# Chunked delta-rule attention plus ternary FFN block: the recurrence remainder now lives in a persistent SBUF tile shared by setup and both branches

A Trainium2 kernel in Tile, reviewed for correctness before it was run.

## The reference

~~~python
import numpy as np
import jax
import jax.numpy as jnp
def _softmax(x, axis=-1):
    return jax.nn.softmax(x, axis=axis)
def _gelu(x):
    return jax.nn.gelu(x, approximate=True)
def _silu(x):
    return jax.nn.silu(x)
def _sigmoid(x):
    return jax.nn.sigmoid(x)
def _layernorm(x, axis=-1, eps=1e-05):
    m = jnp.mean(x, axis=axis, keepdims=True)
    v = jnp.var(x, axis=axis, keepdims=True)
    return (x - m) / jnp.sqrt(v + eps)
def _scatter_add(tgt, idx, src, axis=0):
    return tgt.at[idx].add(src)
def _segment_sum(src, seg, n):
    return jax.ops.segment_sum(src, seg, n)
kernel_name = 'mk_adaln_d1_jaxref_r4_69b49a'
def setup_inputs(seed: int=0):
    np.random.seed(seed)
    _w = jnp.asarray
    def _L0_attn_setup():
        import jax, jax.numpy as jnp
        import numpy as np
        D_MODEL = 256
        HEAD_DIM = 64
        CHUNK = 64
        N_HEADS = D_MODEL // HEAD_DIM
        MEM_ALPHA = 0.03
        def _forward(out, Ww, Wr, decay, log_alpha):
            B, T, D = out.shape
            H, d, C = (N_HEADS, HEAD_DIM, CHUNK)
            x = out.astype(jnp.float32)
            gamma = jax.nn.sigmoid(decay)
            log_gamma = jnp.log(gamma)
            v = (x @ Ww.T).reshape(B, T, H, d).transpose(0, 2, 1, 3)
            xh = x.reshape(B, T, H, d)
            rk = xh / jnp.maximum(jnp.linalg.norm(xh, axis=-1, keepdims=True), 1e-12)
            rk = rk.transpose(0, 2, 1, 3)
            wk = jnp.concatenate([jnp.zeros((B, H, 1, d), jnp.float32), rk[:, :, :-1]], axis=2)
            BH = B * H
            gamma_bh = jnp.tile(gamma, B)
            log_gamma_bh = jnp.tile(log_gamma, B)
            v = v.reshape(BH, T, d)
            rk = rk.reshape(BH, T, d)
            wk = wk.reshape(BH, T, d)
            pad = -T % C
            if pad:
                z = ((0, 0), (0, pad), (0, 0))
                v, rk, wk = (jnp.pad(v, z), jnp.pad(rk, z), jnp.pad(wk, z))
            T_pad = T + pad
            N = T_pad // C
            v = v.reshape(BH, N, C, d)
            rk = rk.reshape(BH, N, C, d)
            wk = wk.reshape(BH, N, C, d)
            p = jnp.arange(C)
            diffs = jnp.maximum(p[:, None] - p[None, :], 0).astype(jnp.float32)
            L = jnp.tril(jnp.exp(diffs * log_gamma_bh[:, None, None]))
            strict = jnp.tril(jnp.ones((C, C), bool), -1)
            A0 = -jnp.where(strict, jnp.einsum('bnid,bnjd->bnij', wk, wk) * L[:, None], 0.0)
            eye = jnp.eye(C, dtype=jnp.float32)
            A = jnp.linalg.inv(eye - A0)
            gp = gamma_bh[:, None, None] ** p[None, :, None]
            gp_tail = gamma_bh[:, None, None] ** (C - 1 - p)[None, :, None]
            gamma_C = (gamma_bh ** C)[:, None, None]
            intra = jnp.where(strict, jnp.einsum('bnid,bnjd->bnij', rk, wk) * L[:, None], 0.0)
            rk_g = rk * gp[:, None]
            wk_g = (wk * gp_tail[:, None]).transpose(0, 1, 3, 2)
            def step(S, inp):
                A_i, v_i, wk_i, rkg_i, wkg_i, intra_i = inp
                v_corr = A_i @ v_i
                wk_corr = A_i @ wk_i
                v_new = v_corr - wk_corr @ S
                o_i = rkg_i @ S + intra_i @ v_new
                S = gamma_C * S + wkg_i @ v_new
                return (S, o_i)
            mv = lambda a: jnp.moveaxis(a, 1, 0)
            S0 = jnp.zeros((BH, d, d), jnp.float32)
            _, o = jax.lax.scan(step, S0, (mv(A), mv(v), mv(wk), mv(rk_g), mv(wk_g), mv(intra)))
            o = jnp.moveaxis(o, 0, 1).reshape(B, H, T_pad, d)
            alpha = jnp.exp(log_alpha)[None, :, None, None]
            o = (alpha * o).transpose(0, 2, 1, 3).reshape(B, T_pad, D)[:, :T]
            return out + (o @ Wr.T).astype(out.dtype)
        key = jax.random.key(seed)
        k0, k1, k2 = jax.random.split(key, 3)
        B, T = (2, 2048)
        out = jax.random.normal(k0, (B, T, D_MODEL), jnp.float32)
        Ww = jax.random.normal(k1, (D_MODEL, D_MODEL), jnp.float32) * 0.02
        Wr = jax.random.normal(k2, (D_MODEL, D_MODEL), jnp.float32) * 0.02
        decay = jnp.full((N_HEADS,), 4.6, jnp.float32)
        log_alpha = jnp.log(jnp.full((N_HEADS,), MEM_ALPHA, jnp.float32))
        return {'out': out, 'Ww': Ww, 'Wr': Wr, 'decay': decay, 'log_alpha': log_alpha}
    _L0_attn_in = _L0_attn_setup()
    def _L0_ffn_setup():
        import jax, jax.numpy as jnp
        import numpy as np
        D_IN, D_HID = (256, 1024)
        def _ternary(key, shape):
            return jax.random.randint(key, shape, -1, 2).astype(jnp.float32)
        def _tlin(x, w, s):
            return jnp.einsum('bsi,oi->bso', x, w) * s
        key = jax.random.key(seed)
        ks = jax.random.split(key, 12)
        inv = lambda fan: 1.0 / np.sqrt(fan).astype(np.float32)
        return {'x': jax.random.normal(ks[0], (4, 512, D_IN), dtype=jnp.float32), 'w1_w': _ternary(ks[1], (D_HID, D_IN)), 'w1_s': jax.random.uniform(ks[2], (D_HID,), dtype=jnp.float32) * inv(D_IN), 'w2_w': _ternary(ks[3], (D_HID, D_IN)), 'w2_s': jax.random.uniform(ks[4], (D_HID,), dtype=jnp.float32) * inv(D_IN), 'h1_w': _ternary(ks[5], (D_HID, D_HID)), 'h1_s': jax.random.uniform(ks[6], (D_HID,), dtype=jnp.float32) * inv(D_HID), 'h2_w': _ternary(ks[7], (D_HID, D_HID)), 'h2_s': jax.random.uniform(ks[8], (D_HID,), dtype=jnp.float32) * inv(D_HID), 'w3_w': _ternary(ks[9], (D_IN, D_HID)), 'w3_s': jax.random.uniform(ks[10], (D_IN,), dtype=jnp.float32) * inv(D_HID)}
    _L0_ffn_in = _L0_ffn_setup()
    _L0_c = _w((lambda *s: np.random.randn(*s).astype(np.float32) * 0.05)(4, 256))
    _L0_wmod = _w((lambda *s: np.random.randn(*s).astype(np.float32) * 0.05)(256, 6 * 256) * 256 ** (-0.5))
    _d = {'L0_attn_out': _L0_attn_in['out'], 'L0_attn_Ww': _L0_attn_in['Ww'], 'L0_attn_Wr': _L0_attn_in['Wr'], 'L0_attn_decay': _L0_attn_in['decay'], 'L0_attn_log_alpha': _L0_attn_in['log_alpha'], 'L0_ffn_w1_w': _L0_ffn_in['w1_w'], 'L0_ffn_w1_s': _L0_ffn_in['w1_s'], 'L0_ffn_w2_w': _L0_ffn_in['w2_w'], 'L0_ffn_w2_s': _L0_ffn_in['w2_s'], 'L0_ffn_h1_w': _L0_ffn_in['h1_w'], 'L0_ffn_h1_s': _L0_ffn_in['h1_s'], 'L0_ffn_h2_w': _L0_ffn_in['h2_w'], 'L0_ffn_h2_s': _L0_ffn_in['h2_s'], 'L0_ffn_w3_w': _L0_ffn_in['w3_w'], 'L0_ffn_w3_s': _L0_ffn_in['w3_s'], 'L0_c': _L0_c, 'L0_wmod': _L0_wmod}
    _x0 = _d['L0_attn_out']
    _d['L0_attn_out'] = jax.random.normal(jax.random.fold_in(jax.random.key(seed), 1), (4, 2048, 256), dtype=_x0.dtype)
    del _x0
    return _d
def reference(L0_attn_out, L0_attn_Ww, L0_attn_Wr, L0_attn_decay, L0_attn_log_alpha, L0_ffn_w1_w, L0_ffn_w1_s, L0_ffn_w2_w, L0_ffn_w2_s, L0_ffn_h1_w, L0_ffn_h1_s, L0_ffn_h2_w, L0_ffn_h2_s, L0_ffn_w3_w, L0_ffn_w3_s, L0_c, L0_wmod):
    def _L0_attn_ref(out, Ww, Wr, decay, log_alpha):
        import jax, jax.numpy as jnp
        import numpy as np
        D_MODEL = 256
        HEAD_DIM = 64
        CHUNK = 64
        N_HEADS = D_MODEL // HEAD_DIM
        MEM_ALPHA = 0.03
        def _forward(out, Ww, Wr, decay, log_alpha):
            B, T, D = out.shape
            H, d, C = (N_HEADS, HEAD_DIM, CHUNK)
            x = out.astype(jnp.float32)
            gamma = jax.nn.sigmoid(decay)
            log_gamma = jnp.log(gamma)
            v = (x @ Ww.T).reshape(B, T, H, d).transpose(0, 2, 1, 3)
            xh = x.reshape(B, T, H, d)
            rk = xh / jnp.maximum(jnp.linalg.norm(xh, axis=-1, keepdims=True), 1e-12)
            rk = rk.transpose(0, 2, 1, 3)
            wk = jnp.concatenate([jnp.zeros((B, H, 1, d), jnp.float32), rk[:, :, :-1]], axis=2)
            BH = B * H
            gamma_bh = jnp.tile(gamma, B)
            log_gamma_bh = jnp.tile(log_gamma, B)
            v = v.reshape(BH, T, d)
            rk = rk.reshape(BH, T, d)
            wk = wk.reshape(BH, T, d)
            pad = -T % C
            if pad:
                z = ((0, 0), (0, pad), (0, 0))
                v, rk, wk = (jnp.pad(v, z), jnp.pad(rk, z), jnp.pad(wk, z))
            T_pad = T + pad
            N = T_pad // C
            v = v.reshape(BH, N, C, d)
            rk = rk.reshape(BH, N, C, d)
            wk = wk.reshape(BH, N, C, d)
            p = jnp.arange(C)
            diffs = jnp.maximum(p[:, None] - p[None, :], 0).astype(jnp.float32)
            L = jnp.tril(jnp.exp(diffs * log_gamma_bh[:, None, None]))
            strict = jnp.tril(jnp.ones((C, C), bool), -1)
            A0 = -jnp.where(strict, jnp.einsum('bnid,bnjd->bnij', wk, wk) * L[:, None], 0.0)
            eye = jnp.eye(C, dtype=jnp.float32)
            A = jnp.linalg.inv(eye - A0)
            gp = gamma_bh[:, None, None] ** p[None, :, None]
            gp_tail = gamma_bh[:, None, None] ** (C - 1 - p)[None, :, None]
            gamma_C = (gamma_bh ** C)[:, None, None]
            intra = jnp.where(strict, jnp.einsum('bnid,bnjd->bnij', rk, wk) * L[:, None], 0.0)
            rk_g = rk * gp[:, None]
            wk_g = (wk * gp_tail[:, None]).transpose(0, 1, 3, 2)
            def step(S, inp):
                A_i, v_i, wk_i, rkg_i, wkg_i, intra_i = inp
                v_corr = A_i @ v_i
                wk_corr = A_i @ wk_i
                v_new = v_corr - wk_corr @ S
                o_i = rkg_i @ S + intra_i @ v_new
                S = gamma_C * S + wkg_i @ v_new
                return (S, o_i)
            mv = lambda a: jnp.moveaxis(a, 1, 0)
            S0 = jnp.zeros((BH, d, d), jnp.float32)
            _, o = jax.lax.scan(step, S0, (mv(A), mv(v), mv(wk), mv(rk_g), mv(wk_g), mv(intra)))
            o = jnp.moveaxis(o, 0, 1).reshape(B, H, T_pad, d)
            alpha = jnp.exp(log_alpha)[None, :, None, None]
            o = (alpha * o).transpose(0, 2, 1, 3).reshape(B, T_pad, D)[:, :T]
            return out + (o @ Wr.T).astype(out.dtype)
        return _forward(out, Ww, Wr, decay, log_alpha)
    def _L0_ffn_ref(x, w1_w, w1_s, w2_w, w2_s, h1_w, h1_s, h2_w, h2_s, w3_w, w3_s):
        import jax, jax.numpy as jnp
        import numpy as np
        D_IN, D_HID = (256, 1024)
        def _ternary(key, shape):
            return jax.random.randint(key, shape, -1, 2).astype(jnp.float32)
        def _tlin(x, w, s):
            return jnp.einsum('bsi,oi->bso', x, w) * s
        h = jax.nn.silu(_tlin(x, w1_w, w1_s)) * _tlin(x, w2_w, w2_s)
        h = jax.nn.gelu(_tlin(h, h1_w, h1_s), approximate=False)
        h = jax.nn.gelu(_tlin(h, h2_w, h2_s), approximate=False)
        return _tlin(h, w3_w, w3_s)
    x = L0_attn_out
    mod = (_silu(L0_c) @ L0_wmod).reshape(L0_c.shape[0], 6, 1, -1)
    sa, ca, ga, sb, cb, gb = (mod[:, 0], mod[:, 1], mod[:, 2], mod[:, 3], mod[:, 4], mod[:, 5])
    ga = (2 * (ga >= 0) - 1) * jnp.maximum(jnp.abs(ga), 0.25)
    gb = (2 * (gb >= 0) - 1) * jnp.maximum(jnp.abs(gb), 0.25)
    h = _layernorm(x, axis=-1) * (1 + ca) + sa
    x = x + ga * _L0_attn_ref(h, L0_attn_Ww, L0_attn_Wr, L0_attn_decay, L0_attn_log_alpha)
    h = _layernorm(x, axis=-1) * (1 + cb) + sb
    x = x + gb * _L0_ffn_ref(h, L0_ffn_w1_w, L0_ffn_w1_s, L0_ffn_w2_w, L0_ffn_w2_s, L0_ffn_h1_w, L0_ffn_h1_s, L0_ffn_h2_w, L0_ffn_h2_s, L0_ffn_w3_w, L0_ffn_w3_s)
    return x
_drawn_inputs = setup_inputs
def setup_inputs(seed=0):
    import zlib
    import numpy as np
    out = dict(_drawn_inputs(seed))
    spreads = {'L0_attn_decay': (4.599999904632568, 0.2), 'L0_attn_log_alpha': (-3.5065579414367676, 0.2)}
    factors = {}
    for name, (base, spread) in spreads.items():
        noise = np.random.default_rng([zlib.crc32(name.encode()), seed]).standard_normal(out[name].shape)
        drawn = base * np.exp(spread * noise) if base else spread * noise
        out[name] = jnp.asarray(drawn.astype(out[name].dtype))
    for name, factor in factors.items():
        out[name] = (out[name] * factor).astype(out[name].dtype)
    return out
~~~

## The kernel before

This version deadlocked:

~~~text
DeadlockException: Deadlock detected!
Tile r_834 (needed by I-835, InstTensorTensor from kernel.py::247) is waiting for a slot of tag 'r' (without tag= or offset=, a tile's tag is its name) of pool 'att' (bufs=1); all of that tag's slots are held by r0_429.
Tile tp_994 (needed by I-995, InstMatmult from kernel.py::146) is waiting for a slot of tag 'a2' of pool 'ps2' (bufs=2); all of that tag's slots are held by O_801, R_800.
If the tiles on a line above must be live at the same time, raise bufs= for their tag or give some of them another tag.
  line 576, in kernel: with tile.TileContext(nc) as tc:
~~~

~~~python
from contextlib import ExitStack
import numpy as np
import concourse.bass as bass
import concourse.tile as tile
from concourse import mybir
from concourse._compat import with_exitstack
F32 = mybir.dt.float32
FR = mybir.dt.float32r
BF = mybir.dt.bfloat16
I32 = mybir.dt.int32
AF = mybir.ActivationFunctionType
ALU = mybir.AluOpType
AX = mybir.AxisListType
PSUM = bass.MemoryType.PSUM
DRAM = bass.MemoryType.DRAM
P = 128
C = 64
K = 32
IDENT, UNIT = 0, 128
KEPT = 128 + 8 * K
DIFF, STRICT, PROW, TAIL = (KEPT + n for n in (0, 64, 128, 192))
NCONST = KEPT + 193
def constants():
    i = np.arange(P)
    t = (i % C)[:, None]
    col = np.arange(C)[None, :]
    out = np.zeros((P, NCONST), np.float32)
    out[:, IDENT:IDENT + P] = np.eye(P)
    unit = np.zeros((P, 8, K), np.float32)
    for n in range(8):
        unit[i, n, 4 * n + i // K] = 1.0
    out[:, UNIT:UNIT + 8 * K] = unit.reshape(P, -1)
    out[:, DIFF:DIFF + C] = np.maximum(col - t, 0)
    out[:, STRICT:STRICT + C] = col > t
    out[:, PROW:PROW + C] = np.arange(C)
    out[:, TAIL] = C - 1 - i % C
    return out
def over(ap, dim, n):
    shape = list(ap.shape)
    shape.insert(dim, n)
    return ap.unsqueeze(dim).to_broadcast(shape)
@with_exitstack
def adaln_block_kernel(ctx: ExitStack, tc: tile.TileContext, x_in, ww, wr, decay, log_alpha, w1, w2, h1, h2, w3, scol,
                       s3, c_t, wmod, consts, out):
    nc = tc.nc
    B, T, D = x_in.shape
    H = decay.shape[0]
    HID = w1.shape[1]
    NK, NH = D // P, HID // P
    NS = T // C
    N = B * C
    EPS = 1e-5
    cp = ctx.enter_context(tc.tile_pool(name="const", bufs=1))
    ps2 = ctx.enter_context(tc.tile_pool(name="ps2", bufs=2, space=PSUM))
    ps1 = ctx.enter_context(tc.tile_pool(name="ps1", bufs=1, space=PSUM))
    pf = ctx.enter_context(tc.tile_pool(name="pf", bufs=3, space=PSUM))
    dp = ctx.enter_context(tc.tile_pool(name="dram", bufs=1, space=DRAM))
    kept = cp.tile([P, KEPT], F32, name="kept")
    ident = kept[:, IDENT:IDENT + P]
    unit = kept[:, UNIT:UNIT + 8 * K].rearrange("q (c i) -> q c i", i=K)
    wwT = cp.tile([P, NK, D], F32, name="wwT")
    wrT = cp.tile([P, NK, D], F32, name="wrT")
    sc = cp.tile([P, 4, NH], F32, name="sc")
    LT = cp.tile([P, 4, C], F32, name="LT")
    NLT = cp.tile([P, 4, C], F32, name="NLT")
    gpT = cp.tile([P, 2, C], F32, name="gpT")
    gtail = cp.tile([P, H], F32, name="gtail")
    gC = cp.tile([P, 2], F32, name="gC")
    mod = cp.tile([P, 4, 2, D], F32, name="mod")
    modT = cp.tile([P, 4, B], F32, name="modT")
    half = cp.tile([P, 8], F32, name="half")
    SA, CA, GA, GB = range(4)
    fw1 = cp.tile([P, NK, HID], FR, name="fw1")
    fw2 = cp.tile([P, NK, HID], FR, name="fw2")
    fh1 = cp.tile([P, NH, HID], FR, name="fh1")
    fh2 = cp.tile([P, NH, HID], FR, name="fh2")
    fw3 = cp.tile([P, NH, D], FR, name="fw3")
    flag = cp.tile([1, 1], I32, name="flag")
    ys = [cp.tile([P, 2, D], F32, name=f"y{n}") for n in range(4)]
    rks = [cp.tile([P, 2, D], F32, name=f"rk{n}") for n in range(2)]
    keys = cp.tile([P, 2, 2, 2, C + 1], F32, name="keys")
    v = cp.tile([P, 2, D], F32, name="v")
    rkg = cp.tile([P, 2, 2, 2, C], F32, name="rkg")
    hid = cp.tile([P, 2, D], F32, name="hid")
    wkgs = [cp.tile([P, 2, D], F32, name=f"wkg{n}") for n in range(2)]
    ITs = [cp.tile([P, 8, C], F32, name=f"IT{n}") for n in range(2)]
    NMT = cp.tile([P, 8, C], F32, name="NMT")
    E = cp.tile([P, 8, C], F32, name="E")
    S = cp.tile([P, 2, 4, C], F32, name="S")
    U = cp.tile([P, K, K], F32, name="U")
    Z = cp.tile([P, 8, K], F32, name="Z")
    Dm = cp.tile([P, 8, K], F32, name="Dm")
    d1 = dp.tile([4, 8, K, K], F32, name="d1")
    d2 = dp.tile([K, 4, 8, K], F32, name="d2")
    nc.vector.memset(half, -0.5)
    nc.gpsimd.memset(keys, 0.0)
    nc.gpsimd.memset(S, 0.0)
    nc.gpsimd.memset(E, 0.0)
    nc.gpsimd.memset(wkgs[0], 0.0)
    ap = ctx.enter_context(tc.tile_pool(name="att", bufs=1))
    st = ctx.enter_context(tc.tile_pool(name="stats", bufs=2))
    def flat(t):
        return t.rearrange("q n d -> q (n d)")
    def heads(t):
        return t.rearrange("q n (a d) -> q (n a) d", d=C)
    def load(s):
        for b in range(2):
            nc.sync.dma_start(out=ys[s % 4][C * b:C * b + C],
                              in_=x_in[b::2, s * C:(s + 1) * C, :].rearrange("q t d -> t q d"))
    def moments(x):
        mv = st.tile([P, 2, 2], F32, tag="mv", name="mv")
        for n in range(2):
            bs = st.tile([P, 6], F32, tag="bs", name="bs")
            nc.vector.bn_stats(bs, x[:, n, :])
            nc.vector.bn_aggr(mv[:, n, :], bs)
        rs = st.tile([P, 2], F32, tag="rs", name="rs")
        nc.vector.tensor_scalar(rs, mv[:, :, 1], EPS, None, ALU.add)
        nc.gpsimd.tensor_tensor(rs, rs, half[:, 0:2], ALU.pow)
        return mv, rs
    def local_norms(s):
        x, rk = ys[s % 4], rks[s % 2]
        mv, rs = moments(x)
        for n in range(2):
            nc.vector.scalar_tensor_tensor(hid[:, n, :], x[:, n, :], mv[:, n, 0:1], mod[:, CA, n, :],
                                           ALU.subtract, ALU.mult)
            nc.vector.scalar_tensor_tensor(hid[:, n, :], hid[:, n, :], rs[:, n:n + 1], mod[:, SA, n, :],
                                           ALU.mult, ALU.add)
        sq = ap.tile([P, 2, D], F32, tag="tmp", name="sq")
        nc.scalar.activation(sq, hid, AF.Square)
        rn = st.tile([P, 8], F32, tag="rn", name="rn")
        nc.vector.tensor_reduce(rn, heads(sq), AX.X, ALU.add)
        nc.vector.tensor_scalar(rn, rn, 1e-24, None, ALU.max)
        nc.gpsimd.tensor_tensor(rn, rn, half, ALU.pow)
        nc.gpsimd.tensor_tensor(heads(rk), heads(hid), over(rn, 2, C), ALU.mult)
    def local_residual(s):
        x = ys[s % 4]
        t = ap.tile([P, 2, D], F32, tag="tmp", name="gh")
        nc.gpsimd.tensor_tensor(t, hid, mod[:, GA], ALU.mult)
        nc.gpsimd.tensor_tensor(x, x, t, ALU.add)
    def local_keys(s, first=False):
        rk, wkg = rks[s % 2], wkgs[s % 2]
        tp = ps2.tile([P, 2, 2, 2, P], F32, tag="a2", name="tp")
        for a, src in enumerate((hid, rk)):
            for p in range(2):
                for n in range(2):
                    nc.tensor.transpose(tp[:, a, p, n, :], src[:, n, p * P:(p + 1) * P], ident)
        hT = ap.tile([P, 2, 2, P], F32, tag="hT", name="hT")
        nc.scalar.copy(hT, tp[:, 0])
        k4 = keys.rearrange("q p n b t -> q (p n b) t")
        if s > 0:
            nc.vector.tensor_copy(k4[:, :, 0:1], k4[:, :, C:C + 1])
        nc.scalar.copy(k4[:, :, 1:C + 1], tp[:, 1].rearrange("q p n (b t) -> q (p n b) t", t=C))
        nc.gpsimd.tensor_tensor(rkg.rearrange("q p n b t -> q p (n b) t"),
                                keys.rearrange("q p n b t -> q p (n b) t")[:, :, :, 1:C + 1], over(gpT, 2, 4), ALU.mult)
        for b in range(2):
            if s > 0:
                nc.sync.dma_start(out=wkg[C * b:C * b + 1], in_=rks[(s - 1) % 2][C * b + C - 1:C * b + C])
            nc.sync.dma_start(out=wkg[C * b + 1:C * b + C], in_=rk[C * b:C * b + C - 1])
        nc.gpsimd.tensor_tensor(wkg.rearrange("q n (a d) -> q n a d", d=C), wkg.rearrange("q n (a d) -> q n a d", d=C),
                                over(over(gtail, 1, 2), 3, C), ALU.mult)
        if not first:
            local_residual(s)
        return hT
    def local_values(s, hT):
        vp = ps1.tile([P, 2, D], F32, tag="a1", name="vp")
        for n in range(2):
            for k in range(NK):
                nc.tensor.matmul(vp[:, n, :], lhsT=hT[:, k, n, :], rhs=wwT[:, k, :], start=k == 0, stop=k == NK - 1)
        nc.scalar.copy(v, vp)
    def local_keys_values(s):
        local_values(s, local_keys(s))
    def local_grams(s):
        IT = ITs[s % 2]
        G = ps2.tile([P, 2, 2, 256], F32, tag="a2", name="G")
        for p in range(2):
            for n in range(2):
                for h in range(2):
                    r = slice(C * h, C * h + C)
                    for b in range(2):
                        nc.tensor.matmul(G[C * b:C * b + C, h, p, n * (C + 1):(n + 1) * (C + 1)],
                                         lhsT=keys[r, p, n, b, 0:C], rhs=keys[r, p, n, b, :], start=True, stop=True)
        g4 = G.rearrange("q h p m -> q (h p) m")[:, :, 0:2 * (C + 1)].rearrange("q a (n t) -> q a n t", t=C + 1)
        nc.vector.tensor_tensor(NMT.rearrange("q (a n) t -> q a n t", n=2), g4[:, :, :, 0:C], over(NLT, 2, 2), ALU.mult)
        nc.vector.tensor_tensor(IT.rearrange("q (a n) t -> q a n t", n=2), g4[:, :, :, 1:C + 1], over(LT, 2, 2),
                                ALU.mult)
        for b in range(2):
            for k in range(2):
                r = slice(C * b + K * k, C * b + K * k + K)
                nc.sync.dma_start(out=d1[2 * b + k].rearrange("u j i -> j u i"), in_=NMT[r, :, K * k:K * k + K])
        for g in range(4):
            nc.sync.dma_start(out=U[K * g:K * g + K], in_=d1.rearrange("x u j i -> (x u) j i"))
        nc.gpsimd.tensor_scalar(Z, unit, 1.0, None, ALU.mult)
    def local_inverse(s, j0, j1):
        for j in range(j0, j1):
            n, w = j // 4 + 1, K - 1 - j
            t = ap.tile([P, 8, K], F32, tag="zt", name="zt")
            nc.vector.tensor_tensor(t[:, 0:n, 0:w], Z[:, 0:n, j:j + 1].to_broadcast([P, n, w]),
                                    over(U[:, j, j + 1:K], 1, n), ALU.mult)
            nc.vector.tensor_tensor(Z[:, 0:n, j + 1:K], Z[:, 0:n, j + 1:K], t[:, 0:n, 0:w], ALU.add)
    def local_blocks(s):
        dst = d2.rearrange("(c g) x u i -> g (x u) c i", g=4)
        for g in range(4):
            nc.sync.dma_start(out=dst[g], in_=Z[K * g:K * g + K])
        for b in range(2):
            for k in range(2):
                r = slice(C * b + K * k, C * b + K * k + K)
                nc.sync.dma_start(out=E[r, :, K * k:K * k + K], in_=d2[:, 2 * b + k])
        nc.vector.transpose(Dm, E[:, :, 0:K])
    def local_merge1(s):
        yp = ps1.tile([P, 8, K], F32, tag="a1", name="yp")
        for u in range(8):
            for b in range(2):
                a = C * b
                nc.tensor.matmul(yp[a + K:a + C, u, :], lhsT=NMT[a:a + K, u, K:C], rhs=Dm[a:a + K, u, :],
                                 start=True, stop=True)
        Y = ap.tile([P, 8, K], F32, tag="Y", name="Y")
        for b in range(2):
            r = slice(C * b + K, C * b + C)
            nc.scalar.copy(Y[r], yp[r])
        return Y
    def local_merge2(s, Y):
        ep = ps1.tile([P, 8, K], F32, tag="a1", name="ep")
        for u in range(8):
            for b in range(2):
                a = C * b
                nc.tensor.matmul(ep[a:a + K, u, :], lhsT=Y[a + K:a + C, u, :], rhs=E[a + K:a + C, u, K:C],
                                 start=True, stop=True)
        for b in range(2):
            r = slice(C * b, C * b + K)
            nc.scalar.copy(E[r, :, K:C], ep[r])
    UNITS = [(p, n, h, b) for p in range(2) for n in range(2) for h in range(2) for b in range(2)]
    def at(p, h):
        return slice(P * p + C * h, P * p + C * h + C)
    def rec_state(s):
        R = ps2.tile([P, 2, 512], F32, tag="a2", name="R")
        O = ps2.tile([P, 2, 512], F32, tag="a2", name="O")
        for p, n, h, b in UNITS:
            r, m = slice(C * h, C * h + C), (2 * n + p) * C
            nc.tensor.matmul(R[C * b:C * b + C, h, m:m + C], lhsT=keys[r, p, n, b, 0:C], rhs=S[r, b, 2 * p + n, :],
                             start=True, stop=True)
        for p, n, h, b in UNITS:
            r, m = slice(C * h, C * h + C), (2 * p + n) * C
            nc.tensor.matmul(O[r, b, m:m + C], lhsT=S[r, b, 2 * p + n, :], rhs=rkg[r, p, n, b, :],
                             start=p == 0 and n == 0, stop=False, skip_group_check=True)
        r = ap.tile([P, 2, D], F32, tag="r", name="r")
        by = "q n (p h e) -> q h (n p) e"
        nc.vector.tensor_tensor(r.rearrange(by, p=2, h=2), v.rearrange(by, p=2, h=2),
                                R[:, :, 0:256].rearrange("q h (m e) -> q h m e", e=C), ALU.subtract)
        return r, O
    def rec_values(s, r):
        V = ps1.tile([P, 2, D], F32, tag="a1", name="V")
        for p, n, h, b in UNITS:
            q, u = slice(C * b, C * b + C), 4 * h + 2 * p + n
            nc.tensor.matmul(V[q, n, at(p, h)], lhsT=E[q, u, :], rhs=r[q, n, at(p, h)], start=True, stop=True)
        vn = ap.tile([P, 2, D], F32, tag="vn", name="vn")
        nc.scalar.copy(vn, V)
        return vn
    def rec_update(s, vn, O):
        wkg, IT = wkgs[s % 2], ITs[s % 2]
        SS = ps2.tile([P, 2, 512], F32, tag="a2", name="SS")
        first = O is None
        if first:
            O = ps2.tile([P, 2, 512], F32, tag="a2", name="O")
        for p, n, h, b in UNITS:
            q, m = slice(C * b, C * b + C), (2 * p + n) * C
            nc.tensor.matmul(SS[C * h:C * h + C, b, m:m + C], lhsT=wkg[q, n, at(p, h)], rhs=vn[q, n, at(p, h)],
                             start=True, stop=True)
        for p, n, h, b in UNITS:
            q, u, m = slice(C * b, C * b + C), 4 * h + 2 * p + n, (2 * p + n) * C
            nc.tensor.matmul(O[C * h:C * h + C, b, m:m + C], lhsT=vn[q, n, at(p, h)], rhs=IT[q, u, :],
                             start=first and p == 0 and n == 0, stop=True, skip_group_check=True)
        oT = ap.tile([P, 4, 2, C], F32, tag="oT", name="oT")
        nc.scalar.copy(oT.rearrange("q m b t -> q b m t"), O[:, :, 0:256].rearrange("q b (m t) -> q b m t", t=C))
        for p in range(2):
            m = slice(2 * p, 2 * p + 2)
            nc.vector.scalar_tensor_tensor(S[:, :, m, :].rearrange("q b m e -> q b (m e)"),
                                           S[:, :, m, :].rearrange("q b m e -> q b (m e)"), gC[:, p:p + 1],
                                           SS[:, :, p * P:(p + 1) * P], ALU.mult, ALU.add)
        return oT
    def rec_out(s, oT):
        y = ys[s % 4]
        ap_ = ps1.tile([P, 2, D], F32, tag="a1", name="ap_")
        for n in range(2):
            for p in range(2):
                nc.tensor.matmul(ap_[:, n, :], lhsT=oT[:, 2 * p + n].rearrange("q b t -> q (b t)"), rhs=wrT[:, p, :],
                                 start=p == 0, stop=p == 1)
        t = ap.tile([P, 2, D], F32, tag="tmp", name="ga")
        nc.vector.tensor_tensor(t, ap_, mod[:, GA], ALU.mult)
        nc.gpsimd.tensor_tensor(y, y, t, ALU.add)
    def split(to, a):
        nc.scalar.copy(to[0], a)
        nc.vector.tensor_tensor(to[1], a, to[0].bitcast(F32), ALU.subtract)
    def ffn_norm(s):
        y = ys[s % 4]
        mv, rs = moments(y)
        xn = ap.tile([P, 2, D], F32, tag="vn", name="xn")
        for n in range(2):
            nc.vector.tensor_scalar(xn[:, n, :], y[:, n, :], mv[:, n, 0:1], rs[:, n:n + 1], ALU.subtract, ALU.mult)
        return xn
    def ffn_turn(s, xn, fp, exact):
        tp = ps1.tile([P, NK, 2, P], F32, tag="a1", name="tpf")
        for k in range(NK):
            for n in range(2):
                nc.tensor.transpose(tp[:, k, n, :], xn[:, n, k * P:(k + 1) * P], ident)
        hm = ap.tile([P, NK, B, C], F32, tag="hm", name="hm")
        for k in range(NK):
            for b in range(B):
                nc.scalar.activation(hm[:, k, b, :], tp[:, k, b // 2, C * (b % 2):C * (b % 2) + C], AF.Identity,
                                     bias=modT[:, k, b:b + 1], scale=modT[:, 2 + k, b:b + 1])
        hm = hm.rearrange("q k b t -> q k (b t)")
        if not exact:
            return hm.unsqueeze(1)
        hs = fp.tile([P, 2, NK, N], FR, tag="hs", name="hs", bufs=1)
        split([hs[:, 0], hs[:, 1]], hm)
        return hs
    class Ffn:
        def __init__(self, s, hs, fp, exact):
            self.s, self.a, self.fp, self.exact = s, hs, fp, exact
            self.parts = 2 if exact else 1
            self.next = None
        def weights(self, w, src, o, n):
            if self.exact:
                return w[:, :, o:o + n]
            t = self.fp.tile([P, src.shape[0] // P, n], F32, tag="w", name="w", bufs=3)
            nc.sync.dma_start(out=t, in_=src[:, o:o + n].rearrange("(k p) o -> p k o", p=P))
            return t
        def acts(self, o):
            if o == 0:
                self.next = self.fp.tile([P, self.parts, NH, N], FR if self.exact else F32, tag="act", name="act")
            to = self.next[:, 0, o, :]
            if self.exact:
                to = self.fp.tile([P, N], F32, tag="raw", name="raw", bufs=3)
            return to
        def done(self, o, to):
            if self.exact:
                split([self.next[:, 0, o, :], self.next[:, 1, o, :]], to)
            if o == NH - 1:
                self.a = self.next
        def product(self, ps, w, lhs_is_w=True, at=None):
            k_n = w.shape[1]
            for k in range(k_n):
                for i in range(self.parts):
                    a = self.a[:, i, k, :] if at is None else self.a[:, i, k, at]
                    wk = w[:, k, :]
                    nc.tensor.matmul(ps, lhsT=wk if lhs_is_w else a, rhs=a if lhs_is_w else wk,
                                     start=k == 0 and i == 0, stop=k == k_n - 1 and i == self.parts - 1)
        def gated(self, o):
            ps = pf.tile([P, 2, N], F32, tag="f", name="ps1")
            for n, (w, src) in enumerate(((fw1, w1), (fw2, w2))):
                self.product(ps[:, n, :], self.weights(w, src, o * P, P))
            to = self.acts(o)
            sg = self.fp.tile([P, N], F32, tag="sg", name="sg", bufs=2)
            nc.scalar.activation(sg, ps[:, 0, :], AF.Silu, scale=sc[:, 0, o:o + 1])
            nc.vector.scalar_tensor_tensor(to, ps[:, 1, :], sc[:, 1, o:o + 1], sg, ALU.mult, ALU.mult)
            self.done(o, to)
        def hidden(self, layer, o):
            w, src = ((fh1, h1), (fh2, h2))[layer]
            ps = pf.tile([P, 2, N], F32, tag="f", name="ps2")
            self.product(ps[:, 0, :], self.weights(w, src, o * P, P))
            to = self.acts(o)
            nc.scalar.activation(to, ps[:, 0, :], AF.Gelu, scale=sc[:, 2 + layer, o:o + 1])
            self.done(o, to)
        def last(self, n):
            if n == 0:
                self.ps = pf.tile([P, 2, D], F32, tag="f", name="ps3")
            for d in (0,) if self.exact else range(0, D, P):
                w = self.weights(fw3, w3, d, D if self.exact else P)
                self.product(self.ps[:, n, d:d + w.shape[2]], w, False, slice(n * P, n * P + P))
            if n == 1:
                y = ys[self.s % 4]
                t = ap.tile([P, 2, D], F32, tag="hm", name="gb")
                nc.vector.tensor_tensor(t, self.ps, mod[:, GB], ALU.mult)
                nc.gpsimd.tensor_tensor(y, y, t, ALU.add)
                for b in range(2):
                    nc.sync.dma_start(out=out[b::2, self.s * C:(self.s + 1) * C, :].rearrange("q t d -> t q d"),
                                      in_=y[C * b:C * b + C])
    su = tc.tile_pool(name="setup", bufs=1)
    with su as su:
        cT = su.tile([P, NK, B], F32, name="cT")
        nc.sync.dma_start(out=cT, in_=c_t.rearrange("(k p) b -> p k b", p=P))
        wm = su.tile([P, NK, 6 * D], F32, name="wm")
        wmv = wmod.rearrange("(k p) o -> p k o", p=P)
        nc.sync.dma_start(out=wm[:, :, 0:2 * D], in_=wmv[:, :, 0:2 * D])
        dec = su.tile([P, 2, H], F32, name="dec")
        nc.sync.dma_start(out=dec[:, 0, :], in_=decay.partition_broadcast(P))
        nc.sync.dma_start(out=dec[:, 1, :], in_=log_alpha.partition_broadcast(P))
        load(0)
        nc.sync.dma_start(out=kept, in_=consts[:, 0:KEPT])
        sk = su.tile([P, NCONST - KEPT], F32, name="sk")
        nc.sync.dma_start(out=sk, in_=consts[:, KEPT:NCONST])
        nc.sync.dma_start(out=wwT, in_=ww.rearrange("(k p) o -> p k o", p=P))
        nc.sync.dma_start(out=wm[:, :, 2 * D:6 * D], in_=wmv[:, :, 2 * D:6 * D])
        nc.sync.dma_start(out=wrT, in_=wr.rearrange("(k p) o -> p k o", p=P))
        load(1)
        s3b = su.tile([P, D], F32, name="s3b")
        nc.sync.dma_start(out=s3b, in_=s3.partition_broadcast(P))
        nc.sync.dma_start(out=sc, in_=scol)
        def part(at, n):
            return sk[:, at - KEPT:at - KEPT + n]
        scT = su.tile([P, NK, B], F32, name="scT")
        nc.scalar.activation(scT, cT, AF.Silu)
        gam = su.tile([P, H], F32, name="gam")
        nc.scalar.activation(gam, dec[:, 0, :], AF.Sigmoid)
        lg = su.tile([P, H], F32, name="lg")
        nc.scalar.activation(lg, gam, AF.Ln)
        scb = su.tile([P, NK, B, C], F32, name="scb")
        nc.vector.tensor_copy(scb, over(scT, 3, C))
        def rows(n, k):
            return scb[:, k, 2 * n:2 * n + 2, :].rearrange("q b t -> q (b t)")
        for n in range(2):
            ps = pf.tile([P, 2, D], F32, tag="f", name="ps_mod")
            for k in range(NK):
                nc.tensor.matmul(ps, lhsT=rows(n, k), rhs=wm[:, k, 0:2 * D], start=k == 0, stop=k == NK - 1)
            nc.scalar.copy(mod[:, SA, n, :], ps[:, 0, :])
            nc.vector.tensor_scalar(mod[:, CA, n, :], ps[:, 1, :], 1.0, None, ALU.add)
        lgc = su.tile([P, 2], F32, name="lgc")
        alc = su.tile([P, 2], F32, name="alc")
        for h in range(2):
            r = slice(C * h, C * h + C)
            nc.vector.tensor_copy(lgc[r, :], lg[r, :].rearrange("q (p h) -> q h p", h=2)[:, h, :])
            nc.vector.tensor_copy(alc[r, :], dec[r, 1, :].rearrange("q (p h) -> q h p", h=2)[:, h, :])
        for p in range(2):
            nc.scalar.activation(gpT[:, p, :], part(PROW, C), AF.Exp, scale=lgc[:, p:p + 1])
            for h in range(2):
                head = 2 * p + h
                nc.scalar.activation(LT[:, 2 * h + p, :], part(DIFF, C), AF.Exp, scale=lg[:, head:head + 1])
        nc.scalar.activation(gtail, lg, AF.Exp, scale=part(TAIL, 1))
        nc.scalar.activation(gC, lgc, AF.Exp, scale=float(C))
        nc.scalar.activation(alc, alc, AF.Exp)
        nc.vector.tensor_tensor(LT, LT, over(part(STRICT, C), 1, 4), ALU.mult)
        nc.vector.tensor_scalar(NLT, LT, -1.0, None, ALU.mult)
        local_norms(0)
        hT = local_keys(0, True)
        local_values(0, hT)
        local_grams(0)
        for j, to in ((2, GA), (5, GB)):
            for n in range(2):
                ps = pf.tile([P, 2, D], F32, tag="f", name="ps_mod")
                for k in range(NK):
                    nc.tensor.matmul(ps[:, 0, :], lhsT=rows(n, k), rhs=wm[:, k, j * D:(j + 1) * D],
                                     start=k == 0, stop=k == NK - 1)
                raw = su.tile([P, D], F32, tag="raw", name="raw", bufs=2)
                nc.scalar.copy(raw, ps[:, 0, :])
                ab = su.tile([P, D], F32, tag="size", name="size", bufs=2)
                nc.vector.scalar_tensor_tensor(ab, raw, -1.0, raw, ALU.mult, ALU.max)
                nc.vector.tensor_scalar(ab, ab, 0.25, None, ALU.max)
                nc.vector.tensor_scalar(raw, raw, 0.0, 2.0, ALU.is_ge, ALU.mult)
                nc.vector.scalar_tensor_tensor(mod[:, to, n, :], raw, -1.0, ab, ALU.add, ALU.mult)
        nc.vector.tensor_tensor(mod[:, GB], mod[:, GB], over(s3b, 1, 2), ALU.mult)
        psT = ps1.tile([P, 512], F32, tag="a1", name="ps_modT")
        for n in range(4):
            for k in range(NK):
                nc.tensor.matmul(psT[:, n * B:n * B + B], lhsT=wm[:, k, 3 * D + n * P:3 * D + (n + 1) * P],
                                 rhs=scT[:, k, :], start=k == 0, stop=k == NK - 1)
        nc.vector.tensor_copy(modT[:, 0:2, :], psT[:, 0:2 * B])
        nc.vector.tensor_scalar(modT[:, 2:4, :], psT[:, 2 * B:4 * B], 1.0, None, ALU.add)
        for p in range(2):
            nc.vector.tensor_scalar(wrT[:, p, :], wrT[:, p, :], alc[:, p:p + 1], None, ALU.mult)
        local_residual(0)
        local_inverse(0, 0, K - 1)
        local_blocks(0)
        local_norms(1)
        r0 = ap.tile([P, 2, D], F32, tag="r", name="r0")
        nc.gpsimd.tensor_scalar(r0, v, 1.0, None, ALU.mult)
        local_values(1, local_keys(1))
        bad = pf.tile([1, 512], F32, tag="f", name="bad")
        ones = su.tile([P, 1], BF, name="ones")
        nc.vector.memset(ones, 1.0)
        count = 0
        for to, of in ((fw1, w1), (fw2, w2), (fh1, h1), (fh2, h2), (fw3, w3)):
            src = of.rearrange("(k p) o -> p k o", p=P)
            per = 1024 // src.shape[2]
            for k in range(0, src.shape[1], per):
                t = su.tile([P, per, src.shape[2]], F32, tag="st", name="st", bufs=4)
                nc.scalar.dma_start(out=t, in_=src[:, k:k + per, :])
                got = to[:, k:k + per, :]
                nc.scalar.copy(got, t)
                ne = su.tile([P, per, src.shape[2]], BF, tag="ne", name="ne", bufs=2)
                nc.vector.tensor_tensor(ne, t, got.bitcast(F32), ALU.not_equal)
                for m in range(2):
                    nc.tensor.matmul(bad, lhsT=ones, rhs=ne.rearrange("q k o -> q (k o)")[:, 512 * m:512 * m + 512],
                                     start=count == 0 and m == 0, stop=count == 21 and m == 1)
                count += 1
        some = su.tile([1, 1], F32, name="some")
        nc.vector.tensor_reduce(some, bad, AX.X, ALU.add)
        nc.vector.tensor_scalar(flag, some, 0.0, None, ALU.is_gt)
    val = nc.values_load(flag, min_val=0, max_val=1)
    def steps(exact):
        with tc.tile_pool(name="ffn", bufs=2) as fp:
            Y = local_merge1(0)
            local_merge2(0, Y)
            vn = rec_values(0, r0)
            local_grams(1)
            oT = rec_update(0, vn, None)
            rec_out(0, oT)
            xn = ffn_norm(0)
            hs = ffn_turn(0, xn, fp, exact)
            r, O = rec_state(1)
            local_inverse(1, 0, K - 1)
            local_blocks(1)
            load(2)
            local_norms(2)
            for s in range(NS):
                f = Ffn(s, hs, fp, exact)
                one, two, three = s + 1 < NS, s + 2 < NS, s + 3 < NS
                if three:
                    load(s + 3)
                f.gated(0)
                f.gated(1)
                if two:
                    hT = local_keys(s + 2)
                f.gated(2)
                f.gated(3)
                f.gated(4)
                if one:
                    Y = local_merge1(s + 1)
                f.gated(5)
                if one:
                    local_merge2(s + 1, Y)
                f.gated(6)
                if two:
                    local_grams(s + 2)
                f.gated(7)
                if one:
                    vn = rec_values(s + 1, r)
                f.hidden(0, 0)
                f.hidden(0, 1)
                j = 0
                for q in range(2, 16):
                    if q == 3 and one:
                        oT = rec_update(s + 1, vn, O)
                    if q == 5 and one:
                        rec_out(s + 1, oT)
                    if q == 8 and two:
                        local_values(s + 2, hT)
                    if q == 8 and one:
                        xn = ffn_norm(s + 1)
                    if q == 10 and one:
                        hs = ffn_turn(s + 1, xn, fp, exact)
                    if q == 12 and three:
                        local_norms(s + 3)
                    f.hidden(q // 8, q % 8)
                    if two:
                        local_inverse(s + 2, j, min(j + 2, K - 1))
                    j = min(j + 2, K - 1)
                if two:
                    local_inverse(s + 2, j, K - 1)
                    local_blocks(s + 2)
                    r, O = rec_state(s + 2)
                f.last(0)
                f.last(1)
    with tc.If(val == 0) as cmp:
        steps(True)
    with cmp.Else():
        steps(False)
def kernel(**inputs):
    import concourse.bacc as _bacc
    from concourse.bass_utils import run_bass_kernel_spmd as _run
    g = {k: np.asarray(v) for k, v in inputs.items()}
    scales = np.stack([g[f"L0_ffn_{k}_s"].reshape(-1, P) for k in ("w1", "w2", "h1", "h2")])
    given = {
        "x": g["L0_attn_out"], "ww": g["L0_attn_Ww"].T, "wr": g["L0_attn_Wr"].T, "decay": g["L0_attn_decay"],
        "log_alpha": g["L0_attn_log_alpha"], "w1": g["L0_ffn_w1_w"].T, "w2": g["L0_ffn_w2_w"].T,
        "h1": g["L0_ffn_h1_w"].T, "h2": g["L0_ffn_h2_w"].T, "w3": g["L0_ffn_w3_w"].T,
        "scol": scales.transpose(2, 0, 1), "s3": g["L0_ffn_w3_s"], "c_t": g["L0_c"].T, "wmod": g["L0_wmod"],
        "consts": constants(),
    }
    nc = _bacc.Bacc("TRN2", target_bir_lowering=False, num_devices=1)
    arrays, args = {}, []
    for name, a in given.items():
        a = np.ascontiguousarray(a)
        arrays[f"in_{name}_dram"] = a
        args.append(nc.dram_tensor(f"in_{name}_dram", a.shape, mybir.dt.from_np(a.dtype), kind="ExternalInput").ap())
    shape = g["L0_attn_out"].shape
    args.append(nc.dram_tensor("out_0_dram", shape, F32, kind="ExternalOutput").ap())
    with tile.TileContext(nc) as tc:
        adaln_block_kernel(tc, *args)
    r = _run(nc, [arrays], core_ids=[0])
    return r.results[0]["out_0_dram"]
~~~

## The change

The kernel runs an adaLN block. It prepares chunks 0 and 1 of a gated delta-rule attention before a runtime branch, then pipelines recurrence, triangular inverse and FFN over 32 chunks, with a float32r path when the ternary weights are exact and an fp32 path otherwise. The remainder `v - wk S` that feeds `rec_values` becomes one constant-pool tile, `rem`. Setup fills it with chunk 0's values and `rec_state` refills it for every later chunk, so no rotating slot is held across the branch.

~~~diff
--- before.py
+++ after.py
@@ -79,8 +79,9 @@
     ys = [cp.tile([P, 2, D], F32, name=f"y{n}") for n in range(4)]
     rks = [cp.tile([P, 2, D], F32, name=f"rk{n}") for n in range(2)]
     keys = cp.tile([P, 2, 2, 2, C + 1], F32, name="keys")
     v = cp.tile([P, 2, D], F32, name="v")
+    rem = cp.tile([P, 2, D], F32, name="rem")
     rkg = cp.tile([P, 2, 2, 2, C], F32, name="rkg")
     hid = cp.tile([P, 2, D], F32, name="hid")
     wkgs = [cp.tile([P, 2, D], F32, name=f"wkg{n}") for n in range(2)]
     ITs = [cp.tile([P, 8, C], F32, name=f"IT{n}") for n in range(2)]
@@ -241,13 +242,12 @@
         for p, n, h, b in UNITS:
             r, m = slice(C * h, C * h + C), (2 * p + n) * C
             nc.tensor.matmul(O[r, b, m:m + C], lhsT=S[r, b, 2 * p + n, :], rhs=rkg[r, p, n, b, :],
                              start=p == 0 and n == 0, stop=False, skip_group_check=True)
-        r = ap.tile([P, 2, D], F32, tag="r", name="r")
         by = "q n (p h e) -> q h (n p) e"
-        nc.vector.tensor_tensor(r.rearrange(by, p=2, h=2), v.rearrange(by, p=2, h=2),
+        nc.vector.tensor_tensor(rem.rearrange(by, p=2, h=2), v.rearrange(by, p=2, h=2),
                                 R[:, :, 0:256].rearrange("q h (m e) -> q h m e", e=C), ALU.subtract)
-        return r, O
+        return rem, O
     def rec_values(s, r):
         V = ps1.tile([P, 2, D], F32, tag="a1", name="V")
         for p, n, h, b in UNITS:
             q, u = slice(C * b, C * b + C), 4 * h + 2 * p + n
@@ -459,10 +459,9 @@
         local_residual(0)
         local_inverse(0, 0, K - 1)
         local_blocks(0)
         local_norms(1)
-        r0 = ap.tile([P, 2, D], F32, tag="r", name="r0")
-        nc.gpsimd.tensor_scalar(r0, v, 1.0, None, ALU.mult)
+        nc.gpsimd.tensor_scalar(rem, v, 1.0, None, ALU.mult)
         local_values(1, local_keys(1))
         bad = pf.tile([1, 512], F32, tag="f", name="bad")
         ones = su.tile([P, 1], BF, name="ones")
         nc.vector.memset(ones, 1.0)
@@ -488,9 +487,9 @@
     def steps(exact):
         with tc.tile_pool(name="ffn", bufs=2) as fp:
             Y = local_merge1(0)
             local_merge2(0, Y)
-            vn = rec_values(0, r0)
+            vn = rec_values(0, rem)
             local_grams(1)
             oT = rec_update(0, vn, None)
             rec_out(0, oT)
             xn = ffn_norm(0)
~~~

## The check

The check is the build for the chip, then a run in the instruction-level simulator with its race detector on. The run must end, and the outputs must be finite and agree with the reference within bounds. The ways it can end:

A. it passes
B. a data race: two accesses to the same memory (SBUF, PSUM or DRAM) that nothing orders, a PSUM bank conflict among them
C. a semaphore race: a wait that different increments can meet, or an increment or clear that is not ordered with a wait and can change what the wait sees
D. deadlock or hang: instructions wait on each other for ever, whether the build finds the cycle, the simulator stops, or the run times out
E. NaN or inf turns up in an output or on the way
F. wrong values: finite, but they differ from the reference by more than the check allows
G. a read of memory that was never written or still holds another tile's data, or an access out of bounds
H. the build refuses the kernel: no space, an operand or instruction that the hardware rules do not allow, or a check of the builder such as low-precision accumulation
I. the chip stops the program with an error

## The review, before the run

**The old cycle.** `r0` was written before the branch and read in both arms, so its only slot of tag `r` stayed held while the first arm wanted another `r`. `R` then could not be released, and `tp` starved. `rem = cp.tile(...)` is allocated once and never rotates, so both reported lines lose their cause. No other rotating tile written in setup is read inside `steps`: `hT`, `tp`, `vp`, `bad`, `zt` and `tmp` all see their last use before the branch.

**`rem` hazards.** Setup copies `v` (chunk 0) into it on GpSimd, and only then does `local_values(1, ...)` overwrite `v`. `rec_values(0, rem)` reads it before `rec_state(1)` writes `v(1) - R`. In trip s, `rec_values(s + 1, r)` precedes `rec_state(s + 2)`. Each value is read once before the next write, and tile tracking orders the engines. The other arm starts from the setup value, because only one arm runs. Shapes match: `(n p)` merges with stride 128, and `R` uses m = 2n+p.

**Tag `a2`, two slots.** `G(1)`; then `SS` and the first `O`; then `R` and `O`. `O` stays live into the next trip while `tp`, `G` and `SS` pass one at a time through the other slot. At the trip's end both are free for the next `R` and `O`. At s=30 the last `O` is consumed, and nothing opens afterwards.

**Other slots, exact arm.** `a1` closes inside each helper. `vn`/`xn` alternate: live to q=3, then from q=8 to q=10. `hT`, `Y`, `oT` and `hs` each have one live tile. `act` needs two and has two. Program order is feasible, so no slot cycle remains.

**Least trusted place: tag `hm` in the fp32 arm.** There `ffn_turn` returns `hm.unsqueeze(1)`, so `hm(s+1)` lives from q=10 of trip s to `gated(7)` of trip s+1. `gb(s)` wants the same single slot at the end of trip s, so program order does not work. Reordering must, and does. While `gb(s)` waits, `ps3` holds one of three `f` slots, and gated work of s+1 uses the other two. That work does not read `y(s)`. `load(s+4)` waits for the store of `y(s)`, but its data is first needed at q=12, after `gated(7)`. The previous failure also shows scheduling continuing well past a blocked tile.

**PSUM.** `a2` takes 2×2 banks, `a1` 1 and `f` 3, for 8 in all. In `rec_state`, `start=p == 0 and n == 0` fires first for each (h, b), clearing bank b on that half's quadrants. Later columns find clear bits and overwrite; `rec_update` then adds. This agrees with the zero region in the Trainium skill's "PSUM — Partial Sum Buffer". Output placement keeps different row tiles apart within each pass: `R`, `G` and `SS` separate by bank, `V`, `yp` and `ep` by quadrant.

**SBUF.** Constants take about 146 KiB, attention 12, and setup 40 or FFN 41, so the peak is near 200 KiB. The Trainium skill's "SBUF — State Buffer" gives about 208 usable. The change moves 2 KiB between pools, so the total is unchanged.

**Uninitialised reads.** `E`, `keys`, `S` and `wkgs[0]` are zeroed. `wkgs[1]` gets all its rows by DMA. `Y` is read only in the rows it was written. `U` is filled for all four groups.

**Numerics.** `NMT[j,i] = A0[i,j]`, and the column solve gives the diagonal inverse blocks. The two merge products give `A22 A0_21 A11`. `E` as `lhsT` therefore applies `A`, and `A(v - wk S)` equals the reference's `v_corr - wk_corr S`. S starts at zero, so chunk 0's remainder is just `v`. Ternary weights survive float32r, so the flag is 0 and the split-activation arm runs. The weight check makes 22 passes, matching `count == 21` for the stop.

**Vector and GpSimd operands.** Each Vector op has at most one PSUM input, and GpSimd touches only SBUF. The new copy is SBUF to SBUF.

Chances: A 80%, B 3%, C 1%, D 7%, E 1%, F 4%, G 1%, H 2%, I 1%.

Forecast: A

## The result

The version passed the check.

## Why

**What the pair of runs decides.** In code order the holder comes first: `r0`, written in setup. The waiter `r` comes later, in `rec_state`, inside the first arm.

The numbers fit `rec_state(1)`. R_800 and O_801 are followed by 32 matmuls, then `r_834` and I-835. Counting on in the exact arm gives:

- 93 numbers for `local_inverse`, 9 for `local_blocks`, 2 for `load(2)`, and 21 for `local_norms(2)`;
- 2 for `load(3)`, then 16 and 15 for the first two gated blocks.

That ends at 993, so `tp_994` is `local_keys(2)` in trip 0.

`r0` was read by `rec_values(0, r0)` in both arms, and the second read lies behind the whole first arm. So `r` waited for `r0`. The subtraction could not run, `R` kept its slot, `O` kept the other until `rec_update`, and `tp` had none.

After the change `rem = cp.tile(...)` is a single tile of its own, and nothing asks for a second slot. `ps2` still has `bufs=2`, yet the `tp` wait is gone too, so it was a consequence and not a second fault.

**Contents of `rem`.** One tile now carries every chunk's remainder, so code order has to be right.

- In setup, `nc.gpsimd.tensor_scalar(rem, v, ...)` stands before `local_values(1, ...)` overwrites `v`. Swapped, chunk 0 would get chunk 1's values.
- In each trip `rec_values(s + 1, r)` stands before `rec_state(s + 2)`. Swapped, Tile would still order the accesses, but in the swapped order, so `rec_values` would read another remainder than its own; whether `a2` would still allow a build in that order is not run. The Python name `r` is only another name for `rem` and protects nothing.

**Tag `a2`.** `O` crosses into the next trip, and `tp`, `G` and `SS` pass through the other slot one at a time. In code order `rec_state(s + 2)` takes two slots after `rec_update` at q=3 has released `O` and `SS`. Placed before q=3, it would in code order need a third slot while the old `O` is still live (not run).

**Accumulation into `O`.** `start=p == 0 and n == 0` opens each bank and partition half once, and `rec_update` adds with `start=first and p == 0 and n == 0`. A start on every unit would clear the written-bits of the neighbouring columns. The later products into those columns would then overwrite the `rkg` part instead of adding to it.

**Tag `hm`, fp32 arm.** `hm(s+1)` is read until `gated(7)` of the next trip, while `gb(s)` wants the one slot earlier in the code. This holds because the gated work can run ahead: `ps3` keeps one of three `f` slots, and that work does not read `y(s)`. Both arms are built, so the pass shows that the scheduler found an order. If `pf` had too few slots to run gated work beside `ps3`, this way out would close (not run).

**What is not settled.** The inputs are ternary and the branch is `val == 0`, so by the code, if the float32r copy keeps -1, 0 and 1, only the exact arm executed. The fp32 arm was built, but its values and its freedom from races are not run. The error margin against the bound and the peak SBUF use are not shown. Whether keeping tag `r` with more `bufs` would also have passed is not run.

## On a chip

By the Trainium skill's "ScalarE: Activation LUTs", activation functions are table approximations with errors of their own, so the error of Gelu, Silu, Exp and Ln on a chip stays open. The split into `hs[:, 0]` and `hs[:, 1]` rests on how float32r copies and products round, about which nothing is shown. The fp32 arm stays open as well, by the code's `val == 0` branch.

## The review in hindsight

The forecast was right. The deciding step was "`rem = cp.tile(...)` is allocated once and never rotates", together with the check that no other rotating setup tile is read inside `steps`. Tracing `rem` trip by trip then covered the risk that the change brings in, one storage place for all chunks.

The review chose its least trusted place well: in the fp32 arm, tag `hm` does not work in program order. Its "Reordering must, and does" was stated more firmly than the argument allowed. It followed the PSUM slots and `y(s)`. It did not follow the `nc.sync` queue, which also carries that arm's weight loads, the store of `y(s)` and `load(s + 4)`. The build bears the conclusion out.

One real gap remains. The review said that the split-activation arm runs, but did not draw the consequence: the check says nothing about the other arm's numbers or races.

It also explained the old cycle without counting the tile numbers. The count from 800 to 994 would have placed both waiters exactly, at `rec_state(1)` and `local_keys(2)`.

## What to carry to other kernels

When a tile written before a runtime branch is read in both arms, its slot stays held through the whole first arm, so look for any tile of the same tag that the arm needs. Of several waiting tiles in a deadlock report, find the one whose wait holds up the others; here one tag was the cause and `a2` only followed. After replacing a rotating tile by a persistent one, check that every value is read, in code order, before the next write, because Tile keeps that order even when it is the wrong one.
